# A change to a kernel

A Trainium2 kernel in raw Bass. Each change is traced through the code before it is run; then its result is given, and at the end why.

## The inputs

From the reference program:

~~~python
kernel_name = 'mk_conv_seq_d2_conv_nchw256_r2_78722a'
~~~

The reference program's inputs, by name, type and shape:

~~~text
x: float32 [16, 128, 32, 32]
L0_conv_ln1_g: float32 [128]
L0_conv_ln1_b: float32 [128]
L0_conv_qkv_w: float32 [384, 128]
L0_conv_qkv_b: float32 [384]
L0_conv_proj_w: float32 [128, 128]
L0_conv_proj_b: float32 [128]
L0_conv_rpb_table: float32 [225, 8]
L0_conv_ln2_g: float32 [128]
L0_conv_ln2_b: float32 [128]
L0_conv_w1: float32 [512, 128]
L0_conv_b1: float32 [512]
L0_conv_w2: float32 [128, 512]
L0_conv_b2: float32 [128]
L0_conv_rpi: int32 [64, 64]
L1_conv_in_w: float32 [128, 128, 1, 1]
L1_conv_in_b: float32 [128]
L1_conv_out_w: float32 [128, 128, 1, 1]
L1_conv_out_b: float32 [128]
L1_conv_dilh_w: float32 [128, 1, 1, 7]
L1_conv_dilv_w: float32 [128, 1, 7, 1]
L1_conv_pyr_w: float32 [4, 32, 4, 3, 3]
L1_conv_pyr_b: float32 [4, 32]
L1_conv_fuse_w: float32 [128, 1, 1, 1]
L1_conv_fuse_b: float32 [128]
L1_conv_dw11_w: float32 [128, 1, 1, 1]
L1_conv_dw11_b: float32 [128]
L1_conv_cr_w: float32 [3, 128, 1, 3, 3]
L1_conv_cr_b: float32 [3, 128]
L1_conv_batt_w1: float32 [16, 128, 1, 1]
L1_conv_batt_b1: float32 [16]
L1_conv_batt_w2: float32 [5, 16, 1, 1]
L1_conv_batt_b2: float32 [5]
L1_conv_conv_w: float32 [128, 128, 1, 1]
L1_conv_conv_b: float32 [128]
L1_conv_fac_w: float32 [128, 128, 1, 1]
L1_conv_fac_b: float32 [128]
L1_conv_fgm_w1: float32 [128, 128, 1, 1]
L1_conv_fgm_b1: float32 [128]
L1_conv_fgm_w2: float32 [128, 128, 1, 1]
L1_conv_fgm_b2: float32 [128]
L1_conv_fgm_alpha: float32 [128, 1, 1]
L1_conv_fgm_beta: float32 [128, 1, 1]
L1_conv_fgm_boost: float32 [128, 1, 1]
L1_conv_vis_w: float32 [1, 128, 3, 3]
L1_conv_vis_b: float32 [1]
L1_conv_base_weights: float32 [5]
~~~

## The kernel

This version passes the check below. Parts that the changes do not touch are left out, as marked.

~~~python
from contextlib import ExitStack
import numpy as np
import concourse.bass as bass
from concourse import mybir
F32 = mybir.dt.float32
I32 = mybir.dt.int32
ALU = mybir.AluOpType
ACT = mybir.ActivationFunctionType
AX = mybir.AxisListType
IMAGES, C, SIDE = 16, 128, 32
TOK = SIDE * SIDE
P = 128
CH = TOK // P
HALF = TOK // 2
WS, HEADS = 8, 8
WT = WS * WS
HD = C // HEADS
WIN = TOK // WT
PAIRS = WIN // 2
# ... lines 20 to 107 left out
def swin_conv_kernel(nc, x, cols, rows, mats, cons, rel_index, out):
    with ExitStack() as ctx:
# ... lines 110 to 138 left out
        rel_bias = sb("rel_bias", HEADS * WT)
        boost = sb("boost", CH, C)
        base = sb("base", ROUTES)
        dc_b2 = sb("dc_b2", P)
        tiny = sb("tiny", 8)
        x_in = sb("x_in", TOK)
        xw = sb("xw", TOK)
        attn_out = xw
        xT = sb("xT", CH, C)
        x1T = xT
        resT = sb("resT", CH, C)
        nT = sb("nT", CH, C)
        nC = sb("nC", TOK)
        qC, kC = sb("qC", TOK), sb("kC", TOK)
        k_heads = sb("k_heads", WIN, HEADS, WT)
        hidden = k_heads[:, 0:8].rearrange("p a h k -> p (a h k)").rearrange("p (f t) -> p f t", f=FC)
        v_pair = sb("v_pair", WIN, HP, 2, HD)
        score = sb("score", 2, HEADS, WT)
        prob = sb("prob", 2, HEADS * WT)
        probT = sb("probT", 2, HP, P)
# ... lines 159 to 165 stand in the diff
        hv, py = sb("hv", SIDE, SIDE), sb("py", SIDE, SIDE)
        xs = sb("xs", TOK)
        xe, xo = sb("xe", TOK), sb("xo", TOK)
        fft = sb("fft", 4, TOK)
        fa, fb, fc, fd = (fft[:, k] for k in range(4))
        relu = fb
        edge_half, edge = sb("edge_half", 256), sb("edge", SIDE, SIDE)
        axis_part = sb("axis_part", SIDE, SIDE)
        edge_cut = axis_part
        y_out = sb("y_out", TOK)
        sums = sb("sums", 4)
        vec = sb("vec", 16)
        batt_wide = sb("batt_wide", P)
        route = sb("route", 4, ROUTES)
        cr_scaled = sb("cr_scaled", 3, 9)
        cr_bias = sb("cr_bias", 3)
        mix = sb("mix", 8)
        bank = [ctx.enter_context(nc.psum_tensor(f"bank{i}", [P, HALF], F32)) for i in range(8)]
        loaded = sem("loaded")
        weights_raw_used = sem("weights_raw_used")
# ... lines 186 to 268 left out
        w_sb = sem("w_sb")
        r2_ps = sem("r2_ps")
        ge_sb = sem("ge_sb")
        go_sb = sem("go_sb")
# ... lines 273 to 290 left out
        hv_sb = sem("hv_sb")
        py_sb = sem("py_sb")
        part_sb = sem("part_sb")
        part_added = sem("part_added")
        gated_sb = sem("gated_sb")
        mixed_sb = sem("mixed_sb")
        relu_sb = sem("relu_sb")
        out_ps = sem("out_ps")
        out_sb = sem("out_sb")
        def grid(ap):
            return ap.rearrange("p (h w) -> p h w", w=SIDE)
        def natural_windows(ap, a):
            return ap.rearrange("p (a r b s) -> p a b r s", a=4, r=WS, b=4)[:, a]
        def windows(ap, a):
            return ap[:, 256 * a:256 * a + 256].rearrange("p (b r s) -> p b r s", b=4, r=WS)
        xs_hw = xs.rearrange("p (w h) -> p h w", w=SIDE)
        act_in = act[:, PAD:PAD + SIDE, PAD:PAD + SIDE]
        DVE_HEADS, ACT_HEADS = range(0, 5), range(5, HEADS)
        def head_mask(h):
            at = CONS["head_mask"][0] + h
# ... lines 311 to 317 stand in the diff
            sp.dma_start(cons_sb[:], cons).then_inc(loaded, 16)
            sp.dma_start(mats_sb[:], mats).then_inc(loaded, 16)
            sp.dma_start(cols_sb[:], cols).then_inc(loaded, 16)
            sp.dma_start(rows_sb[:], rows.broadcast_to([P, NROWS])).then_inc(loaded, 16)
            sp.dma_start(k_heads[:, 0:8].rearrange("p a h k -> p (a h k)").bitcast(I32),
                         rel_index.broadcast_to([P, WT * WT])).then_inc(loaded, 16)
            sp.dma_start(x_in[:], x[0]).then_inc(x_loaded, 16)
            def load(i):
                sp.wait_ge(xw_ready, i)
                sp.dma_start(x_in[:], x[i]).then_inc(x_loaded, 16)
            def store(n):
                sp.wait_ge(out_sb, 2 * n + 2)
                sp.dma_start(out[n], y_out[:]).then_inc(stored, 16)
            load(1)
            with sp.Fori(0, IMAGES - 2) as n:
                load(n + 2)
                store(n)
            store(IMAGES - 2)
            store(IMAGES - 1)
            sp.wait_ge(stored, 16 * IMAGES)
        @block.tensor
        def _(pe):
# ... lines 340 to 349 left out
            oh = [k_heads[:, 8:16].rearrange("p a h k -> p (a h k)"), fft[:].rearrange("p a t -> p (a t)")]
# ... lines 351 to 359 left out
            def turn4(dst, src, k):
                for c in range(4):
                    at = (4 * k + c) * P
                    last = pe.transpose(dst[:, c * P:(c + 1) * P], src[:, at:at + P], ident)
                return last
            def multiply4(dst, src, k, weights, first=None):
                for c in range(4):
                    at = (4 * k + c) * P
                    rhs = first if first is not None and at == 0 else weights
                    last = pe.matmul(dst[:, c * P:(c + 1) * P], src[:, at:at + P], rhs, start=True, stop=True)
# ... lines 370 to 381 left out
            def queries_keys(i):
                for k in range(2):
                    pe.wait_ge(xT_sb, 2 * i + k + 1)
                    pe.wait_ge(nC_sb, 2 * i + k + 1)
                    pe.matmul(bank[k][:], w_qkv[:, 0:C], nC[:, HALF * k:HALF * k + HALF],
                              start=True, stop=True).then_inc(q_ps, 1)
                for k in range(2):
                    pe.matmul(bank[2 + k][:], w_qkv[:, C:2 * C], nC[:, HALF * k:HALF * k + HALF],
                              start=True, stop=True).then_inc(k_ps, 1)
            def v(i):
                wv = w_qkv[:, 2 * C:3 * C].rearrange("p (g e d) -> p e g d", g=HP, e=2)
                for k in range(2):
                    pe.wait_ge(q_sb, 2 * i + k + 1)
                    for w in range(8):
                        t = nC[:, (8 * k + w) * WT:(8 * k + w + 1) * WT]
# ... lines 397 to 400 left out
            def scores(i, j):
# ... lines 402 to 409 left out
                for e in range(2):
                    w = 2 * j + e
                    last = pe.matmul(bank[2 + j % 2][64 * e:64 * e + 64, :], qC[:, w * WT:(w + 1) * WT],
                                     k_heads[:, w].rearrange("p h k -> p (h k)"), start=True, stop=True)
# ... lines 414 to 438 left out
            def n2_transposes(i, k):
                pe.wait_ge(n2T_sb, 2 * i + k + 1)
                pe.wait_ge(pT_sb, 8 * i + 8)
                pe.wait_ge(o_sb, 2 * i + 2)
                turn4(bank[k], nT_flat, k).then_inc(n2T_ps, 1)
            def mlp(i):
                def up(t):
                    k, f = divmod(t, FC)
                    b = (2, 3, 0, 1, 2, 3, 1, 2)[t]
                    if t < 2:
                        pe.wait_ge(x1_sb, 2 * i + t + 1)
                    elif t < 4:
                        pe.wait_ge(n2C_sb, 2 * i + t - 1)
                    else:
                        pe.wait_ge(up_sb, 8 * i + (1, 2, 4, 5)[t - 4])
                    pe.wait_ge(n2C_sb, 2 * i + k + 1)
                    pe.matmul(bank[b][:], w_up[:, f * P:(f + 1) * P], nC[:, HALF * k:HALF * k + HALF],
                              start=True, stop=True).then_inc(up_ps, 1)
                def down(k):
                    b = (0, 3)[k]
                    pe.wait_ge(up_sb, 8 * i + 4 + 4 * k)
                    for c in range(4):
                        pe.matmul(bank[b][:, c * P:(c + 1) * P], x1T[:, 4 * k + c], ident, is_transpose=True,
                                  start=(c == 0), stop=False)
                    for f in range(FC):
# ... lines 464 to 470 stand in the diff
                up(7)
                down(1)
            def in_conv(n):
                for k in range(2):
                    pe.wait_ge(xm_sb, 2 * n + k + 1)
                    pe.wait_ge(bo_sb, 2 * n)
                    pe.matmul(bank[4 + k][:], mat("in"), xm[:, HALF * k:HALF * k + HALF],
                              start=True, stop=True).then_inc(in_ps, 1)
            def tap(rows0, nrows, dil, t):
                y, x_ = rows0 + PAD + (t // 3 - 1) * dil, PAD + (t % 3 - 1) * dil
                return act[:, y:y + nrows, x_:x_ + SIDE]
            def edge_conv(n):
                pe.wait_ge(act_sb, 2 * n + 2)
                pe.wait_ge(out_sb, 2 * n)
                for t in range(9):
                    for q in range(4):
                        last = pe.matmul(bank[7][32 * q:32 * q + 32, 0:256], w_vis[:, t], tap(8 * q, 8, 1, t),
                                         start=(t == 0), stop=(t == 8))
                last.then_inc(edge_ps, 1)
            def gap_products(n):
# ... lines 491 to 509 left out
            def pyramid(n, k, taps):
                pe.wait_ge(act_sb, 2 * n + 2)
                for t in taps:
# ... lines 513 to 515 left out
                if taps[-1] == 8:
# ... lines 517 to 567 left out
            def last_even(n):
                for k in range(2):
                    pe.wait_ge(te_sb, 2 * n + k + 1)
                    multiply4(bank[6 + k], fc, k, con("idft_h")).then_inc(be_ps, 1)
            def last_odd(n):
                for k in range(2):
                    pe.wait_ge(to_sb, 2 * n + k + 1)
                    multiply4(bank[4 + k], fd, k, con("idft_h")).then_inc(bo_ps, 1)
            def out_conv(n):
                for k in range(2):
                    pe.wait_ge(relu_sb, n + 1)
                    pe.wait_ge(be_sb, 2 * n + k + 1)
                    pe.matmul(bank[6 + k][:], mat("out"), relu[:, HALF * k:HALF * k + HALF],
                              start=True, stop=True).then_inc(out_ps, 1)
            def conv_early(n, j):
                if j == 0:
                    pyramid(n, 1, range(0, 4))
                elif j == 1:
                    pyramid(n, 1, range(4, 9))
                elif j == 2:
                    dft_rows(n)
                elif j == 3:
# ... lines 590 to 601 stand in the diff
                elif j == 2:
# ... lines 603 to 612 stand in the diff
                queries_keys(i)
                v(i)
                scores(i, 0)
                scores(i, 1)
                for j in range(PAIRS):
                    prob_transposes(i, j)
                    if j + 2 < PAIRS:
                        scores(i, j + 2)
                    values(i, j)
# ... lines 622 to 628 stand in the diff
                x_transposes(i)
                edge_conv(n)
                gap_products(n)
                pyramid(n, 0, range(0, 3))
                n_transposes(i)
                mid_products(n)
                queries_keys(i)
                edge_spread(n)
                v(i)
                scores(i, 0)
                scores(i, 1)
                pyramid(n, 0, range(3, 9))
                for j in range(PAIRS):
                    if j == PAIRS - 1:
                        project(i, 0)
                    conv_early(n, j)
                    prob_transposes(i, j)
                    if j + 2 < PAIRS:
                        scores(i, j + 2)
                    conv_late(n, j)
                    values(i, j)
# ... lines 650 to 656 stand in the diff
                in_conv(n)
                edge_conv(n)
                gap_products(n)
                pyramid(n, 0, range(0, 9))
                mid_products(n)
                edge_spread(n)
                for j in range(PAIRS):
                    conv_early(n, j)
                    conv_late(n, j)
                last_odd(n)
                out_conv(n)
            swin_only(0)
            with pe.Fori(0, IMAGES - 1) as n:
                both(n, n + 1)
            conv_only(IMAGES - 1)
        @block.vector
        def _(dve):
            dve.memset(ones[:], 1.0)
            dve.memset(eps[:], LN_EPS)
            dve.memset(cut_bias[:], 1.3)
            dve.memset(y_out[:, P:2 * P], 0.0)
            dve.wait_ge(loaded, 16 * LOADS)
            index = k_heads[:, 0:8].rearrange("p a h k -> p (a h k)").bitcast(I32)
            oh = [k_heads[:, 8:16].rearrange("p a h k -> p (a h k)"), fft[:].rearrange("p a t -> p (a t)")]
# ... lines 681 to 685 left out
            dve.tensor_scalar(fuse_bias[:], col("pyr_b"), col("fuse_w"), col("fuse_b"), ALU.mult, ALU.add)
            dve.tensor_scalar(two_b1[:], row("fgm_b1"), 2.0, None, ALU.mult)
            dve.tensor_scalar(dc_b2[:], row("fgm_b2"), float(TOK), None, ALU.mult)
            for g in range(CH):
                at = CONS["high"][0] + g
                dve.tensor_scalar(boost[:, g], row("boost"), cons_sb[:, at:at + 1], 1.0, ALU.mult, ALU.add)
            dve.tensor_reduce(tiny[:, 0:1], row("base"), AX.X, ALU.max)
            dve.drain()
            dve.tensor_scalar(base[:], row("base"), tiny[:, 0:1], None, ALU.subtract).then_inc(setup_z, 1)
            dve.wait_ge(fold_ps, 1)
            scale = float(HD) ** -0.5
            dve.tensor_scalar(fold_b[:, 0:1], bank[0][:, 0:1], col("q_b"), scale, ALU.add, ALU.mult)
            dve.tensor_scalar(fold_b[:, 1:2], bank[0][:, 1:2], col("k_b"), None, ALU.add)
            dve.tensor_scalar(fold_b[:, 2:3], bank[0][:, 2:3], col("v_b"), None, ALU.add)
            dve.tensor_tensor(fold_b[:, 3:3 + FC], bank[0][:, 3:3 + FC],
                              cols_sb[:, COLS["b1"][0]:COLS["b1"][0] + FC], ALU.add)
            dve.drain()
            dve.tensor_scalar(y_out[:, 0:P], ones[:], fold_b[:, 2:3], None, ALU.mult)\
               .then_inc(v_wide_ready, 1)
            dve.tensor_scalar(w_qkv[:, 0:C], w_qkv[:, 0:C], col("ln1_g"), scale, ALU.mult, ALU.mult)
# ... lines 706 to 708 left out
            dve.tensor_reduce(tiny[:, 1:2], base[:], AX.X, ALU.add)
            dve.drain()
            dve.reciprocal(tiny[:, 2:3], tiny[:, 1:2])
            dve.drain()
            dve.tensor_scalar(base[:], base[:], tiny[:, 2:3], None, ALU.mult)
            dve.wait_ge(shift_ps, 1)
            dve.tensor_tensor(proj_shift[:], bank[1][:, 0:P], row("proj_b"), ALU.add)
            dve.wait_ge(rel_ps, 1)
            dve.tensor_copy(rel_bias[:], bank[2][:])
            dve.drain()
            dve.sem_inc(setup_dve, 1)
            def norm_stats(source, done, chunks=range(CH)):
                for c in chunks:
                    dve.bn_stats(stats[:, c], source(c))
                dve.drain()
# ... lines 724 to 726 left out
            def normalise(source, done, chunks=range(CH)):
                part = slice(chunks[0], chunks[-1] + 1)
                dve.reciprocal(rstd[:, part], std[:, part])
                dve.drain()
# ... lines 731 to 743 left out
            def keys(i):
                for k in range(2):
                    dve.wait_ge(k_ps, 2 * i + k + 1)
                    dve.wait_ge(kh_act, i)
                    dve.tensor_scalar(kC[:, HALF * k:HALF * k + HALF], bank[2 + k][:], fold_b[:, 1:2], None,
                                      ALU.add).then_inc(k_sb, 1)
            def key_heads(i):
                dve.drain()
                dve.wait_ge(down_ps, 2 * i)
                for h in DVE_HEADS:
                    last = dve.tensor_scalar(k_heads[:, :, h], kC.rearrange("p (w k) -> p w k", w=WIN),
                                             head_mask(h), None, ALU.mult)
                last.then_inc(kh_dve, 1)
            def bias_max(i, j):
# ... lines 758 to 760 left out
                dve.tensor_tensor(score[:, j % 2].rearrange("p h k -> p (h k)"), bank[2 + j % 2][:], rel_bias[:],
                                  ALU.add).then_inc(s_biased, 1)
                dve.drain()
                dve.tensor_reduce(row_max[:, j % 2], score[:, j % 2], AX.X, ALU.max).then_inc(s_max, 1)
            def row_sums(i, j):
                dve.wait_ge(s_exp, 8 * i + j + 1)
                dve.tensor_reduce(row_sum[:, j % 2], score[:, j % 2], AX.X, ALU.add)
                dve.drain()
                dve.reciprocal(row_inv[:, j % 2], row_sum[:, j % 2]).then_inc(s_inv, 1)
            def residual_stats(i, k):
                dve.wait_ge(proj_ps, 2 * i + k + 1)
                dve.wait_ge(res_sb, i + 1)
                dve.tensor_tensor(x1T[:, 4 * k:4 * k + 4].rearrange("p c d -> p (c d)"), bank[2 + k][:],
                                  resT[:, 4 * k:4 * k + 4].rearrange("p c d -> p (c d)"), ALU.add)\
                   .then_inc(x1_sb, 1)
                dve.drain()
# ... lines 777 to 780 left out
            def swin_out(i, k):
# ... lines 782 to 784 left out
                for a in range(2):
                    last = dve.tensor_scalar(natural_windows(xm[:], 2 * k + a), windows(bank[(0, 3)[k]][:], a),
                                             col("b2"), None, ALU.add)
                last.then_inc(xm_sb, 1)
            def gap(n):
                dve.wait_ge(act_sb, 2 * n + 2)
                dve.tensor_scalar(vec[:, 0:1], sums[:, 0:1], sums[:, 1:2], 1.0 / TOK, ALU.add, ALU.mult)\
                   .then_inc(gap_sb, 1)
            def attention_vectors(n):
                dve.wait_ge(gap_ps, n + 1)
                dve.wait_ge(abs_sb, n + 1)
                dve.tensor_scalar(vec[:, 1:2], bank[6][:, 0:1], col("fac_b"), None, ALU.add)
                dve.tensor_scalar(vec[0:BATT, 4:5], bank[6][0:BATT, 1:2], col("batt_b1")[0:BATT], 0.0,
                                  ALU.add, ALU.max)
                dve.drain()
                dve.tensor_scalar(vec[:, 2:3], vec[:, 1:2], -1.0, None, ALU.mult)
                dve.tensor_scalar(batt_wide[0:BATT], ones[0:BATT], vec[0:BATT, 4:5], None, ALU.mult)
                dve.drain()
                dve.tensor_tensor(vec[:, 3:4], vec[:, 1:2], vec[:, 2:3], ALU.max)
                dve.drain()
                dve.tensor_scalar(vec[:, 5:6], sums[:, 2:3], vec[:, 3:4], 1.0 / TOK, ALU.mult, ALU.mult)\
                   .then_inc(mid_sb, 1)
            def scaled_input(n):
                dve.wait_ge(mid_ps, n + 1)
                dve.tensor_tensor(route[:, 0], bank[6][:, 8:8 + ROUTES], row("batt_b2"), ALU.add)\
                   .then_inc(route_z, 1)
                dve.tensor_scalar(vec[:, 6:7], bank[6][:, 2:3], col("conv_b"), vec[:, 3:4], ALU.add, ALU.mult)
                dve.drain()
                dve.tensor_scalar(xs[:], xs[:], vec[:, 6:7], None, ALU.mult).then_inc(xs_sb, 1)
            def route_logits(n):
                dve.wait_ge(route_e, n + 1)
                dve.tensor_tensor(route[:, 2], route[:, 1], base[:], ALU.mult)
                dve.drain()
                dve.tensor_reduce(vec[:, 7:8], route[:, 2], AX.X, ALU.max)
                dve.drain()
                dve.tensor_scalar(route[:, 0], route[:, 2], vec[:, 7:8], None, ALU.subtract)\
                   .then_inc(route_d, 1)
            def route_weights(n):
                dve.wait_ge(route_f, n + 1)
                dve.tensor_reduce(vec[:, 8:9], route[:, 1], AX.X, ALU.add)
                dve.drain()
                dve.reciprocal(vec[:, 9:10], vec[:, 8:9])
                dve.drain()
                cw = route[:, 3]
                dve.tensor_scalar(cw, route[:, 1], vec[:, 9:10], None, ALU.mult)
                dve.drain()
                dve.wait_ge(py_sb, n)
                at = COLS["cr_w"][0]
                dve.tensor_tensor(cr_scaled[:], cols_sb[:, at:at + 27].rearrange("p (a t) -> p a t", a=3),
# ... lines 834 to 840 left out
                dve.drain()
                dve.tensor_tensor(mix[:, 4:5], cr_bias[:, 0:1], cr_bias[:, 1:2], ALU.add).then_inc(cw_sb, 1)
            def taps(n, which):
                for t in which:
                    a, k = divmod(t, 9)
                    src = (hor, ver)[a][:, k // 3:k // 3 + SIDE, k % 3:k % 3 + SIDE]
                    dve.drain()
                    if t == 9:
                        dve.wait_ge(axis_sb, 2 * n + 2)
                    if t == 0:
                        dve.wait_ge(axis_sb, 2 * n + 1)
                        dve.wait_ge(relu_sb, n)
                        last = dve.tensor_scalar(hv[:], src, cr_scaled[:, a, k:k + 1], mix[:, 4:5], ALU.mult, ALU.add)
                    else:
                        last = dve.scalar_tensor_tensor(hv[:], src, cr_scaled[:, a, k:k + 1], hv[:], ALU.mult,
                                                        ALU.add)
                    if t == 17:
                        last.then_inc(hv_sb, 1)
            def boosted(n):
                for k in range(2):
                    dve.wait_ge(w_ps, 2 * n + k + 1)
                    dve.wait_ge(t_ps, 2 * n + 2)
                    last = dve.tensor_tensor(fb[:, HALF * k:HALF * k + HALF], bank[6 + k][:],
                                             boost[:, 4 * k:4 * k + 4].rearrange("p g c -> p (g c)"), ALU.mult)
                last.then_inc(w_sb, 1)
# ... lines 866 to 871 stand in the diff
                    dve.tensor_tensor(fd[:, h], bank[4 + k][:], fb[:, h], ALU.mult).then_inc(go_sb, 1)
            def mix_input(n):
                dve.wait_ge(abs_sb, n + 1)
                dve.scalar_tensor_tensor(grid(xm[:]), act_in, mix[:, 0:1], grid(xm[:]), ALU.mult, ALU.add)
                dve.drain()
                dve.scalar_tensor_tensor(grid(xm[:]), xs_hw, mix[:, 3:4], grid(xm[:]), ALU.mult, ALU.add)\
                   .then_inc(xm_mixed, 1)
            def mixture(n):
                dve.wait_ge(gated_sb, n + 1)
                dve.wait_ge(mag_sb, n + 1)
# ... lines 882 to 892 stand in the diff
                keys(i)
                key_heads(i)
                bias_max(i, 0)
                bias_max(i, 1)
                for j in range(PAIRS):
                    row_sums(i, j)
                    if j + 2 < PAIRS:
                        bias_max(i, j + 2)
                residual_stats(i, 0)
                norm2(i, 0)
                residual_stats(i, 1)
                norm2(i, 1)
                swin_out(i, 0)
                swin_out(i, 1)
            def both(n, i):
                gap(n)
                norm1_stats(i)
                attention_vectors(n)
                norm1(i)
                scaled_input(n)
                keys(i)
                key_heads(i)
                route_logits(n)
                route_weights(n)
                mix_input(n)
                taps(n, range(0, SLOT_TAPS[0]))
                bias_max(i, 0)
# ... lines 920 to 928 stand in the diff
                norm2(i, 1)
                taps(n, range(SLOT_TAPS[PAIRS], 18))
                swin_out(i, 0)
                mixture(n)
                swin_out(i, 1)
            def conv_only(n):
                gap(n)
                attention_vectors(n)
                scaled_input(n)
                route_logits(n)
                route_weights(n)
# ... lines 940 to 945 stand in the diff
            swin_only(0)
            with dve.Fori(0, IMAGES - 1) as n:
                both(n, n + 1)
            conv_only(IMAGES - 1)
        @block.scalar
        def _(act_):
            act_.wait_ge(setup_z, 1)
            act_.activation(base[:], base[:], ACT.Exp).then_inc(setup_exp, 1)
            act_.wait_ge(setup_dve, 1)
            act_.wait_ge(zeroed, 1)
            def to_windows(i):
                act_.wait_ge(x_loaded, 16 * i + 16)
                act_.wait_ge(proj_ps, 2 * i)
                for a in range(4):
                    last = act_.activation(windows(xw[:], a), natural_windows(x_in[:], a), ACT.Copy)
                last.then_inc(xw_ready, 1)
            def x_copy(i):
                for k in range(2):
                    act_.wait_ge(xT_ps, 2 * i + k + 1)
                    act_.wait_ge(down_ps, 2 * i)
                    act_.activation(xT[:, 4 * k:4 * k + 4].rearrange("p c d -> p (c d)"), bank[k][:], ACT.Copy)\
                        .then_inc(xT_sb, 1)
            def deviation1(i):
                act_.wait_ge(ln1_var, i + 1)
                act_.activation(std[:], mv[:, :, 1], ACT.Sqrt, bias=eps[:]).then_inc(ln1_std, 1)
            def deviation2(i, k):
                act_.wait_ge(ln2_var, 2 * i + k + 1)
                act_.activation(std[:, 4 * k:4 * k + 4], mv[:, 4 * k:4 * k + 4, 1], ACT.Sqrt, bias=eps[:])\
                    .then_inc(ln2_std, 1)
            def copy(dst, src):
                return act_.activation(dst, src, ACT.Copy)
            def half(ap, k):
                return ap[:, HALF * k:HALF * k + HALF]
            def n_copy(i):
                for k in range(2):
                    act_.wait_ge(nT_ps, 2 * i + k + 1)
# ... lines 982 to 988 stand in the diff
                    act_.wait_ge(q_ps, 2 * i + k + 1)
                    act_.activation(qC[:, HALF * k:HALF * k + HALF], bank[k][:], ACT.Identity, bias=fold_b[:, 0:1])\
                        .then_inc(q_sb, 1)
            def key_heads(i):
                act_.wait_ge(k_sb, 2 * i + 2)
                act_.wait_ge(down_ps, 2 * i)
                for h in ACT_HEADS:
                    last = act_.activation(k_heads[:, :, h], kC.rearrange("p (w k) -> p w k", w=WIN), ACT.Copy,
                                           scale=head_mask(h))
                last.then_inc(kh_act, 1)
            def v_copy(i):
                for k in range(2):
                    act_.wait_ge(v_ps, 2 * i + k + 1)
                    for e in range(2):
                        dst = v_pair[64 * e:64 * e + 64, 8 * k:8 * k + 8, :, e].rearrange("p w g d -> p (w g) d")
                        src = bank[k][64 * e:64 * e + 64, :].rearrange("p (w d) -> p w d", d=HD)
                        last = act_.activation(dst, src, ACT.Copy)
                    last.then_inc(v_sb, 1)
            def exponent(i, j):
                act_.wait_ge(s_sub, 8 * i + j + 1)
                act_.activation(score[:, j % 2].rearrange("p h k -> p (h k)"),
                                score[:, j % 2].rearrange("p h k -> p (h k)"), ACT.Exp).then_inc(s_exp, 1)
            def prob_copy(i, j):
                act_.wait_ge(pT_ps, 8 * i + j + 1)
                act_.activation(probT[:, j % 2].rearrange("p g t -> p (g t)"), bank[0][:], ACT.Copy)\
                    .then_inc(pT_sb, 1)
            def attention_copy(i, k):
                act_.wait_ge(o_ps, 8 * i + 4 * k + 4)
                act_.activation(attn_out[:, HALF * k:HALF * k + HALF], bank[1][:], ACT.Copy).then_inc(o_sb, 1)
# ... lines 1018 to 1030 left out
            def magnitudes(n):
                act_.drain()
# ... lines 1033 to 1047 left out
                    act_.wait_ge(gated_sb, n)
                    act_.activation(edge[:, 16 * k:16 * k + 16], bank[6 + k].rearrange("p (h w) -> p h w", w=SIDE),
                                    ACT.Identity, bias=ones[:, 0:1]).then_inc(edge_sb, 1)
            def edge_cuts(n):
                act_.drain()
                act_.wait_ge(axis_sb, 2 * n + 2)
                act_.activation(edge_cut[:], edge[:], ACT.Identity, bias=cut_bias[:], scale=-0.3).then_inc(cut_sb, 1)
            def pyr_copy(n, k):
                act_.wait_ge(pyr_ps, 2 * n + k + 1)
                act_.wait_ge(py_sb, n)
                act_.activation(pyr[:, 1 + 16 * k:17 + 16 * k, 1:1 + SIDE],
                                bank[4 + k].rearrange("p (h w) -> p h w", w=SIDE), ACT.Identity, bias=fuse_bias[:],
                                scale=col("fuse_w")).then_inc(pyr_sb, 1)
            def pyr_tap(n, k):
                src = pyr[:, k // 3:k // 3 + SIDE, k % 3:k % 3 + SIDE]
                if k == 0:
                    act_.drain()
                    act_.wait_ge(gated_sb, n)
                    act_.wait_ge(cw_sb, n + 1)
                    act_.activation(py[:], src, ACT.Identity, bias=cr_bias[:, 2:3], scale=cr_scaled[:, 2, 0:1])\
                        .then_inc(part_sb, 1)
# ... lines 1069 to 1075 stand in the diff
            def rows_of(ps):
                return ps.rearrange("c (b a) -> c b a", a=SIDE)
            def square(dst, ps, k):
                to = dst.rearrange("c (h j w) -> c j h w", j=CH, w=4)[:, 4 * k:4 * k + 4]
                return act_.activation(to, ps.rearrange("c (j h w) -> c j h w", j=4, w=4), ACT.Square)
            def x2_copy(n):
                for k in range(2):
                    act_.wait_ge(x2_ps, 2 * n + k + 1)
                    copy(half(fa, k), bank[6 + k][:]).then_inc(x2_sb, 1)
            def row_spectrum_copy(n):
                for k in range(2):
                    act_.wait_ge(h_ps, 2 * n + k + 1)
                    copy(other_order(fb, k), rows_of(bank[4 + k])).then_inc(h_sb, 1)
            def spectrum_turn_copy(n):
                for k in range(2):
                    act_.wait_ge(t_ps, 2 * n + k + 1)
                    copy(half(fa, k), bank[6 + k][:]).then_inc(t_sb, 1)
            def r_even_copy(n):
                for k in range(2):
                    act_.wait_ge(r1_ps, 2 * n + k + 1)
# ... lines 1096 to 1113 left out
            def square_even(n):
                for k in range(2):
                    act_.wait_ge(be_ps, 2 * n + k + 1)
                    square(fa, bank[6 + k], k).then_inc(be_sb, 1)
            def square_odd(n):
                for k in range(2):
                    act_.wait_ge(bo_ps, 2 * n + k + 1)
                    square(fb, bank[4 + k], k).then_inc(bo_sb, 1)
            def magnitude(n):
                act_.wait_ge(sq_sb, n + 1)
                act_.activation(fa, fa, ACT.Sqrt).then_inc(mag_sb, 1)
            def rectify(n):
                act_.wait_ge(mixed_sb, n + 1)
                act_.activation(grid(relu), hv[:], ACT.Relu, bias=mix[:, 1:2]).then_inc(relu_sb, 1)
            def out_copy(n):
                for k in range(2):
                    act_.wait_ge(out_ps, 2 * n + k + 1)
                    act_.wait_ge(stored, 16 * n)
                    act_.activation(y_out[:, HALF * k:HALF * k + HALF], bank[6 + k][:], ACT.Identity,
                                    bias=col("out_b")).then_inc(out_sb, 1)
            def conv_early(n, j):
                if j == 0:
                    pyr_copy(n, 0)
                elif j == 2:
# ... lines 1138 to 1149 stand in the diff
                    x2_copy(n)
                elif j == 2:
# ... lines 1152 to 1161 stand in the diff
            def swin_only(i):
                to_windows(i)
                x_copy(i)
                deviation1(i)
                n_copy(i)
                queries(i)
                key_heads(i)
                v_copy(i)
                exponent(i, 0)
                exponent(i, 1)
                for j in range(PAIRS):
                    prob_copy(i, j)
                    if j + 2 < PAIRS:
                        exponent(i, j + 2)
                    if j == 4:
                        attention_copy(i, 0)
                deviation2(i, 0)
                attention_copy(i, 1)
                n2_copy(i, 0)
                deviation2(i, 1)
                n2_copy(i, 1)
                mlp_gelu(i)
            def both(n, i):
# ... lines 1185 to 1190 left out
                edge_sigmoid(n)
                route_sigmoid(n)
                queries(i)
                key_heads(i)
                route_exponent(n)
                v_copy(i)
                edge_copy(n)
                exponent(i, 0)
                exponent(i, 1)
                for j in range(PAIRS):
                    conv_early(n, j)
                    prob_copy(i, j)
                    if j == 4:
                        attention_copy(i, 0)
                    conv_late(n, j)
                    if j + 2 < PAIRS:
                        exponent(i, j + 2)
                    pyr_taps(n, j)
                deviation2(i, 0)
                attention_copy(i, 1)
# ... lines 1211 to 1216 stand in the diff
                rectify(n)
                out_copy(n)
            def conv_only(n):
                in_gelu(n)
                magnitudes(n)
                edge_sigmoid(n)
                route_sigmoid(n)
                route_exponent(n)
                edge_copy(n)
                for j in range(PAIRS):
# ... lines 1227 to 1232 stand in the diff
                out_copy(n)
            swin_only(0)
            with act_.Fori(0, IMAGES - 1) as n:
                both(n, n + 1)
            conv_only(IMAGES - 1)
        @block.gpsimd
        def _(pool):
            pool.memset(act[:], 0.0)
            for padded in (hor, ver, pyr):
                pool.memset(padded[:], 0.0)
            pool.memset(v_pair[:], 0.0)
            pool.drain()
            pool.sem_inc(zeroed, 1)
            pool.wait_ge(setup_dve, 1)
            def residual_in(i):
                pool.wait_ge(xT_sb, 2 * i + 2)
                pool.sem_inc(pool_turns)
                pool.wait_ge(x1_sb, 2 * i)
                pool.sem_inc(pool_turns)
                pool.tensor_tensor(resT[:], xT[:], proj_shift[:].unsqueeze(1).broadcast_to([P, CH, C]), ALU.add)\
                    .then_inc(res_sb, 1)
            def less_max(i, j):
                pool.wait_ge(s_max, 8 * i + j + 1)
                pool.sem_inc(pool_turns)
                pool.tensor_tensor(score[:, j % 2], score[:, j % 2],
                                   row_max[:, j % 2].unsqueeze(2).broadcast_to([P, HEADS, WT]), ALU.subtract)\
                    .then_inc(s_sub, 1)
# ... lines 1260 to 1271 left out
            def axis_conv(n, a, offsets):
                dst, name = ((hor, "dilh"), (ver, "dilv"))[a]
                body = dst[:, 1:1 + SIDE, 1:1 + SIDE]
                for off in offsets:
# ... lines 1276 to 1290 left out
                    pool.drain()
                    pool.tensor_scalar(axis_part[part], of, weight, 1.0, ALU.mult, ALU.mult)
                    pool.drain()
                    last = pool.tensor_tensor(body[part], body[part], axis_part[part], ALU.add)
# ... lines 1295 to 1305 left out
                                   two[:, :, 31:16:-1].unsqueeze(3).broadcast_to([P, 2, 15, 2]), op)
                return pool.tensor_tensor(d[:, 0, :, 0:2], two[:, :, 0:17:16], two[:, :, 0:17:16], op)
            def even_odd(n):
                pool.wait_ge(xs_sb, n + 1)
                pool.sem_inc(pool_turns)
                pool.wait_ge(r2_ps, 2 * n)
                pool.sem_inc(pool_turns)
                mirrored(xe[:], ALU.add).then_inc(xe_sb, 1)
                mirrored(xo[:], ALU.subtract).then_inc(xo_sb, 1)
            def even_bias(n):
                pool.wait_ge(r1_sb, 2 * n + 2)
                pool.sem_inc(pool_turns)
                f = fc.rearrange("p (g c) -> p g c", g=CH)
                pool.tensor_tensor(f, f, two_b1[:].unsqueeze(1).broadcast_to([P, CH, C]), ALU.add)
            def even_product(n):
                pool.wait_ge(w_sb, 2 * n + 2)
                pool.sem_inc(pool_turns)
                pool.drain()
                pool.tensor_tensor(fc, fc, fb, ALU.mult).then_inc(ge_sb, 1)
            def add_part(n, k):
# ... lines 1326 to 1332 stand in the diff
            def gate_pyramid(n):
                pool.wait_ge(cut_sb, n + 1)
                pool.sem_inc(pool_turns)
                pool.wait_ge(xm_mixed, n + 1)
                pool.sem_inc(pool_turns)
                pool.tensor_tensor(py[:], py[:], edge_cut[:], ALU.mult)
                pool.drain()
                pool.tensor_tensor(py[:], py[:], grid(xm[:]), ALU.add).then_inc(pyramid_gated, 1)
            def gate_axes(n):
                pool.wait_ge(hv_sb, n + 1)
                pool.sem_inc(pool_turns)
                pool.wait_ge(edge_sb, 2 * n + 2)
                pool.sem_inc(pool_turns)
                pool.tensor_tensor(hv[:], hv[:], edge[:], ALU.mult)
                pool.drain()
                pool.tensor_tensor(hv[:], hv[:], py[:], ALU.add).then_inc(gated_sb, 1)
            def square_sum(n):
                pool.wait_ge(be_sb, 2 * n + 2)
                pool.sem_inc(pool_turns)
                pool.wait_ge(bo_sb, 2 * n + 2)
                pool.sem_inc(pool_turns)
                pool.tensor_tensor(fa, fa, fb, ALU.add).then_inc(sq_sb, 1)
            def swin_only(i):
                residual_in(i)
                less_max(i, 0)
                less_max(i, 1)
                for j in range(PAIRS):
                    normalise(i, j)
                    if j + 2 < PAIRS:
                        less_max(i, j + 2)
            def both(n, i):
                residual_in(i)
                axis_conv(n, 0, OFFSETS)
                even_odd(n)
                axis_conv(n, 1, OFFSETS[:2])
                less_max(i, 0)
# ... lines 1369 to 1385 stand in the diff
            def conv_only(n):
                axis_conv(n, 0, OFFSETS)
                even_odd(n)
                axis_conv(n, 1, OFFSETS)
                add_part(n, 1)
                add_part(n, 2)
                even_bias(n)
                even_product(n)
                for k in range(3, 9):
                    add_part(n, k)
                gate_pyramid(n)
                square_sum(n)
                gate_axes(n)
            swin_only(0)
            with pool.Fori(0, IMAGES - 1) as n:
                both(n, n + 1)
            conv_only(IMAGES - 1)
def kernel(**inputs):
    import concourse.bacc as bacc
    from concourse.bass_utils import run_bass_kernel_spmd
# ... lines 1406 to 1448 left out
    arrays = {
        "x_dram": np.ascontiguousarray(a["x"].reshape(IMAGES, C, TOK)),
# ... lines 1451 to 1459 left out
    args.append(nc.dram_tensor("out_dram", (IMAGES, C, TOK), F32, kind="ExternalOutput").ap())
# ... lines 1461 to 1464 left out
~~~

## The check

Each version is built for the chip and then run in the instruction-level simulator with its race detector on. The run must end, and the outputs must be finite and agree with the reference within bounds. A version can fail by a data race, a semaphore race, a deadlock, NaN or inf, wrong values, a read of memory that it has not written, or a refusal by the build. The simulator fills memory that was never written with NaN and refuses most reads of bytes that still belong to an earlier tile.

## Change 1, to the kernel above

~~~diff
--- before.py
+++ after.py
@@ -159,7 +159,8 @@
         stats, mv = sb("stats", CH, 6), sb("mv", CH, 2)
         std, rstd = sb("std", CH), sb("rstd", CH)
         row_max, row_sum, row_inv = sb("row_max", 2, HEADS), sb("row_sum", 2, HEADS), sb("row_inv", 2, HEADS)
-        parts = (kC, nC)
+        parts = (kC, nC, kC, nC, kC, k_heads[:, 14:16].rearrange("p w h k -> p (w h k)"), kC,
+                 k_heads[:, 14:16].rearrange("p w h k -> p (w h k)"), kC)
         xm = sb("xm", TOK)
         act = sb("act", SP, SP)
         hor, ver, pyr = sb("hor", S1, S1), sb("ver", S1, S1), sb("pyr", S1, S1)
@@ -311,7 +312,7 @@
             return cons_sb[:, at:at + 1]
         block = ctx.enter_context(nc.Block())
         LOADS = 5
-        PYR_TAPS = (0, 0, 2, 3, 4, 6, 7, 8, 9)
+        PYR_TAPS = (0, 0, 2, 3, 3, 4, 5, 5, 6, 9)
         SLOT_TAPS = (1, 2, 4, 6, 7, 8, 9, 10, 11)
         @block.sync
         def _(sp):
@@ -464,7 +465,10 @@
                         last = pe.matmul(bank[b][:], w_down[:, f * P:(f + 1) * P],
                                          hidden[:, f, HALF * k:HALF * k + HALF], start=False, stop=(f == FC - 1))
                     last.then_inc(down_ps, 1)
-                for t in range(6):
+                for t in range(3):
+                    up(t)
+                n2_transposes(i, 1)
+                for t in range(3, 6):
                     up(t)
                 down(0)
                 up(6)
@@ -590,12 +594,10 @@
                     r_even(n)
                 elif j == 4:
                     r_odd(n)
-                elif j == 5:
+                elif j == 6:
                     inverse_odd(n)
-                elif j == 6:
+                elif j == 7:
                     turn_odd(n)
-                elif j == 7:
-                    last_even(n)
             def conv_late(n, j):
                 if j == 1:
                     x2_conv(n)
@@ -603,10 +605,12 @@
                     turn_spectrum(n)
                 elif j == 3:
                     dft_columns(n)
-                elif j == 4:
+                elif j == 5:
                     inverse_even(n)
-                elif j == 5:
+                elif j == 6:
                     turn_even(n)
+                elif j == 7:
+                    last_even(n)
             def swin_only(i):
                 x_transposes(i)
                 n_transposes(i)
@@ -622,7 +626,6 @@
                 project(i, 0)
                 project(i, 1)
                 n2_transposes(i, 0)
-                n2_transposes(i, 1)
                 mlp(i)
             def both(n, i):
                 in_conv(n)
@@ -650,7 +653,6 @@
                 last_odd(n)
                 project(i, 1)
                 n2_transposes(i, 0)
-                n2_transposes(i, 1)
                 mlp(i)
                 out_conv(n)
             def conv_only(n):
@@ -866,6 +868,7 @@
                 dve.drain()
                 dve.tensor_tensor(fb[0:1, 0:C], fb[0:1, 0:C], dc_b2[0:1], ALU.add).then_inc(w_sb, 1)
             def odd_product(n):
+                dve.drain()
                 for k in range(2):
                     h = slice(HALF * k, HALF * k + HALF)
                     dve.wait_ge(r2_ps, 2 * n + k + 1)
@@ -882,11 +885,10 @@
                 dve.scalar_tensor_tensor(hv[:], grid(fa), mix[:, 2:3], hv[:], ALU.mult, ALU.add)\
                    .then_inc(mixed_sb, 1)
             def conv_slot(n, j):
-                taps(n, range(SLOT_TAPS[j], SLOT_TAPS[j + 1]))
-                if j == 3:
+                if j == 4:
                     boosted(n)
-                if j == 4:
                     odd_product(n)
+                taps(n, range(SLOT_TAPS[j] + 1, SLOT_TAPS[j + 1]))
             def swin_only(i):
                 norm1_stats(i)
                 norm1(i)
@@ -920,9 +922,10 @@
                 bias_max(i, 1)
                 for j in range(PAIRS):
                     row_sums(i, j)
-                    conv_slot(n, j)
+                    taps(n, range(SLOT_TAPS[j], SLOT_TAPS[j] + 1))
                     if j + 2 < PAIRS:
                         bias_max(i, j + 2)
+                    conv_slot(n, j)
                 residual_stats(i, 0)
                 norm2(i, 0)
                 residual_stats(i, 1)
@@ -940,6 +943,7 @@
                 mix_input(n)
                 taps(n, range(0, SLOT_TAPS[0]))
                 for j in range(PAIRS):
+                    taps(n, range(SLOT_TAPS[j], SLOT_TAPS[j] + 1))
                     conv_slot(n, j)
                 taps(n, range(SLOT_TAPS[PAIRS], 18))
                 mixture(n)
@@ -982,7 +986,6 @@
                     copy(half(nC, k), bank[2 + k][:]).then_inc(nC_sb, 1)
             def n2_copy(i, k):
                 act_.wait_ge(n2T_ps, 2 * i + k + 1)
-                act_.wait_ge(py_sb, i)
                 copy(half(nC, k), bank[k][:]).then_inc(n2C_sb, 1)
             def queries(i):
                 for k in range(2):
@@ -1069,7 +1072,7 @@
                     return
                 if k > 2:
                     act_.wait_ge(part_added, 8 * n + k - 2)
-                act_.activation(grid(parts[k % 2]), src, ACT.Copy, scale=cr_scaled[:, 2, k:k + 1])\
+                act_.activation(grid(parts[k][:, 0:TOK]), src, ACT.Copy, scale=cr_scaled[:, 2, k:k + 1])\
                     .then_inc(part_sb, 1)
             def other_order(dst, k):
                 return dst.rearrange("c (a b) -> c b a", b=SIDE)[:, 16 * k:16 * k + 16]
@@ -1138,12 +1141,10 @@
                     row_spectrum_copy(n)
                 elif j == 3:
                     r_even_copy(n)
-                elif j == 5:
+                elif j == 6:
                     inverse_odd_copy(n)
-                elif j == 6:
+                elif j == 7:
                     turn_odd_copy(n)
-                elif j == 7:
-                    square_even(n)
             def conv_late(n, j):
                 if j == 1:
                     pyr_copy(n, 1)
@@ -1152,10 +1153,12 @@
                     spectrum_turn_copy(n)
                 elif j == 3:
                     edge_cuts(n)
-                elif j == 4:
+                elif j == 5:
                     inverse_even_copy(n)
-                elif j == 5:
+                elif j == 6:
                     turn_even_copy(n)
+                elif j == 7:
+                    square_even(n)
             def pyr_taps(n, j):
                 for k in range(PYR_TAPS[j], PYR_TAPS[j + 1]):
                     pyr_tap(n, k)
@@ -1211,6 +1214,7 @@
                 n2_copy(i, 0)
                 square_odd(n)
                 deviation2(i, 1)
+                pyr_taps(n, PAIRS)
                 n2_copy(i, 1)
                 magnitude(n)
                 mlp_gelu(i)
@@ -1227,6 +1231,7 @@
                     conv_early(n, j)
                     conv_late(n, j)
                     pyr_taps(n, j)
+                pyr_taps(n, PAIRS)
                 square_odd(n)
                 magnitude(n)
                 rectify(n)
@@ -1326,7 +1331,7 @@
                 pool.drain()
                 pool.wait_ge(part_sb, 9 * n + k + 1)
                 pool.sem_inc(pool_turns)
-                pool.tensor_tensor(py[:], py[:], grid(parts[k % 2]), ALU.add).then_inc(part_added, 1)
+                pool.tensor_tensor(py[:], py[:], grid(parts[k][:, 0:TOK]), ALU.add).then_inc(part_added, 1)
                 if k == 8:
                     pool.drain()
                     pool.sem_inc(py_sb, 1)
@@ -1369,17 +1374,17 @@
                 less_max(i, 1)
                 for j in range(PAIRS):
                     normalise(i, j)
+                    if j + 2 < PAIRS:
+                        less_max(i, j + 2)
                     if j < 3:
                         axis_conv(n, 1, OFFSETS[2 + j:3 + j])
                     elif j == 4:
                         even_bias(n)
                         even_product(n)
-                    if j + 2 < PAIRS:
-                        less_max(i, j + 2)
-                    if j > 1:
-                        add_part(n, j - 1)
-                add_part(n, 7)
-                add_part(n, 8)
+                    else:
+                        add_part(n, (1, 0, 2, 3, 4)[j - 3])
+                for k in range(5, 9):
+                    add_part(n, k)
                 gate_pyramid(n)
                 square_sum(n)
                 gate_axes(n)
~~~

### Trace

1. The diff in order.
   - `parts`: nine entries; kC for even k, nC for 1 and 3, k_heads windows 14:16 for 5 and 7.
   - `PYR_TAPS`: (0,0,2,3,3,4,5,5,6,9), with a new call at index PAIRS.
   - `mlp`: `n2_transposes(i, 1)` sits between up(2) and up(3), banks 0 to 3.
   - PE `conv_early`/`conv_late`: the inverse_even, inverse_odd, turn_even and turn_odd stages are a slot later; last_even stays at j=7 but moves from `conv_early` to `conv_late`.
   - DVE: drain in `odd_product`; `boosted` and `odd_product` both at j=4; the first tap of a slot precedes `bias_max`.
   - ACT: `n2_copy` loses `wait_ge(py_sb, i)`; copies are shifted like PE; taps 6 to 8 come late.
   - Pool: `less_max` is earlier; `add_part` is respread.

2. Shapes. `k_heads[:, 14:16]` has 2*8*64 = 1024 elements per partition, which is TOK, so `grid` gives 32 by 32. The operand is SBUF F32, legal for ACT and Pool. No allocation is added.

3. Counts. ACT taps: j=1 gives 0,1; j=2 gives 2; j=4 gives 3; j=5 gives 4; j=7 gives 5; index 8 gives 6,7,8. That is each of nine once, so `part_sb` gains 9 per n. Pool: j=3 adds part 1, j=5, 6, 7 add 2, 3, 4, and the tail adds 5 to 8. The tuple entry 0 belongs to j=4, which takes the elif. `part_added` gains 8 per n. DVE taps: slots give 1; 2,3; 4,5; 6; 7; 8; 9; 10; then 11 to 17, with tap 0 earlier. All 18 occur once.

4. Is any part buffer overwritten before Pool reads it? Tap k>2 waits `part_added >= 8n+k-2`, meaning add k-2 is done. Tap 3 (nC) follows add 1, tap 4 (kC) add 2, tap 6 add 4, tap 7 (k_heads) add 5, tap 8 add 6. Tap 5 opens a fresh buffer. Every reuse distance is two, so the wait covers it.

5. Can tap 5 overwrite keys that `scores` still reads? Windows 14 and 15 are read by `scores(i, 7)`, issued on PE at j=5. ACT issues tap 5 at j=7 after `prob_copy(i, 7)`, which waits `pT_ps >= 8i+8`. Those transposes follow scores 7 on PE, and the Trainium skill states that matmuls complete in program order. `hidden` covers windows 0:8 only, so GELU and the down matmuls do not meet parts 5 and 7.

6. Next image: who holds off `key_heads` from windows 14:16 while part 7 is read? DVE ends the previous trip with `mixture`, whose `wait_ge(gated_sb, n+1)` is met by `gate_axes`, after Pool's drain and adds. DVE `keys` and `key_heads` come after that. ACT's heads wait `k_sb` from those DVE keys, so its writes are ordered too. The same chain covers kC.

7. Removed wait. `n2_copy(i, 0)` writes nC, last used as part 3. Is add 3 certain by then? Tap 5, earlier on ACT at j=7, waits `part_added >= 8n+3`, the completion of add 3. No later part uses nC. For `swin_only(0)` there are no parts. `pyr_copy` keeps its own `py_sb` wait and `route_weights` keeps its one for cr_scaled, so those hazards do not rely on the removed line.

8. MLP banks. up(0) goes to bank 2 after `x1_sb 2i+1`, up(1) to bank 3 after `x1_sb 2i+2`, up(2) to bank 0 after `n2C_sb 2i+1`, when the copy out of bank 0 is done. `n2_transposes(i, 1)` writes bank 1 after `o_sb 2i+2`, the last attention read. up(3) writes bank 1 after `n2C_sb 2i+2`. The first ups read nC half 0 while `n2_copy(i, 1)` writes half 1, which are disjoint.

9. Could this ordering lock? ACT runs deviation2(0), attention_copy(1), n2_copy(0), square_odd, deviation2(1), taps 6 to 8, n2_copy(1), magnitude, mlp_gelu. attention_copy(1) feeds project(1), then residual_stats(1) supplies x1 and the variance. n2_copy(0) needs only n2_transposes(0). PE up(0) to up(2) need no GELU result, since only t>=4 waits `up_sb`. n2_copy(1) needs n2_transposes(1), which PE reaches after up(2). square_odd needs `last_odd`, which precedes project(1). No cycle appears.

10. Pool and ACT coupling. At j=3 add 1 needs tap 1 (ACT j=1). ACT tap 3 at j=4 needs that add. Pool j=4: less_max(6) needs bias_max(6), which DVE now issues before boosted. Then even_product waits `w_sb 2n+2`, from DVE boosted, fed by turn_spectrum (PE 2 late) and dft_columns (3 late). odd_product needs r_odd (PE 4 early). Pool j=5: normalise(5), less_max(7), add 2; ACT tap 4 after exponent(7) waits add 2. Pool 6 add 3 needs tap 3; Pool 7 add 4 needs tap 4; tap 5 at ACT j=7 waits add 3. Tail adds 5 to 8 alternate with taps 5 to 8, none of which requires a later Pool gate. `magnitude` follows tap 8, so `square_sum` can be reached. These all advance.

11. FFT stages. The old order was inverse_even, inverse_odd, turn_even, turn_odd, last_even; the new slots 5L, 6E, 6L, 7E, 7L keep it on both PE and ACT. The bodies of the inverse stages are left out. Boosted's reads of banks 6 and 7 are complete before `ge_sb`, via `w_sb`, if inverse_even waits it as before; odd_product's reads precede `go_sb`. The bodies did not change, and no new stage enters between dft_columns and inverse_even on PE.

12. DVE neighbours. Previously taps with a drain separated boosted's row-0 add into fb from odd_product's read. Now they are adjacent, and the added `dve.drain()` restores that separation. Each tap starts with its own drain for hv. bias_max after a tap touches score and row_max, not hv. Tap 9 at j=6 waits `axis_sb 2n+2`, and Pool ends that axis at j=2.

13. Pool neighbours. normalise then less_max now touch each other as in `swin_only`; the score slot is refilled by bias_max, and less_max waits for `s_max`, which bias_max raises after the refill. add_part begins with a drain, and even_product drains after even_bias. `edge_cuts` at ACT 3 late waits the axis finished at Pool j=2, after less_max(4), which needs scores(4) from PE j=2 and bias_max from DVE j=2, all available.

14. conv_only. Pool adds 1 and 2, then the even product, then 3 to 8. Tap 3 waits add 1, tap 4 add 2, tap 5 at j=7 add 3, behind even_product, whose inputs come by slot 4. Taps 6 to 8 precede square_odd, and their adds need nothing from it.

15. Weighing. No fault was found on a printed line. The riskiest access is the nC overwrite in `n2_copy` without the `py_sb` wait, closed by tap 5's `wait_ge(part_added, 8n+3)`. Next is part 5 in k_heads, closed by `pT_ps >= 8i+8`. The hidden waits of the shifted FFT stages leave slight doubt. The forecast is a pass.

Verdict before the run: it passes the check (chance of passing: 86 in 100).

### Result

The version passed the check.

## Why change 1 passed

A near version failed with a data race:

~~~text
RaceCondition: Single-core race (core 0)
READ(fft) without proper synchronization with prior op WRITE(fft) which is DVE instruction #221, but this READ is only synchronized with DVE instructions through #220.
Prior Instruction I-1899 : DVE TensorTensor out=[dt.float32@fft_set+1024:[[4096, 1], [1, 128]]] in=[dt.float32@fft_set+1024:[[4096, 1], [1, 128]], dt.float32@dc_b2_set:[[128, 1], [1, 128]]] op=AluOpType.add  update:S[w_sb]++1
[cut]
~~~

From that version to this one:

~~~diff
--- before.py
+++ after.py
@@ -869,4 +869,5 @@
                 dve.tensor_tensor(fb[0:1, 0:C], fb[0:1, 0:C], dc_b2[0:1], ALU.add).then_inc(w_sb, 1)
             def odd_product(n):
+                dve.drain()
                 for k in range(2):
                     h = slice(HALF * k, HALF * k + HALF)
@@ -986,5 +987,4 @@
             def n2_copy(i, k):
                 act_.wait_ge(n2T_ps, 2 * i + k + 1)
-                act_.wait_ge(py_sb, i)
                 copy(half(nC, k), bank[k][:]).then_inc(n2C_sb, 1)
             def queries(i):
~~~

The place most easily broken is the move of `boosted(n)` to directly before `odd_product(n)` at `j == 4`. `boosted` ends with a DVE add into `fb[0:1, 0:C]`. The first multiply of `odd_product` reads `fb[:, h]` with h starting at 0, so it reads that row. Its `dve.wait_ge(r2_ps, 2 * n + k + 1)` waits for PE and does not order the DVE add.

In the passing kernel `boosted` sat at `j == 3` and `odd_product` at `j == 4`, with `taps` between them, and each tap begins with `dve.drain()`. This version restores that order with the added `dve.drain()`.

The near version lacked the drain. Its message names the prior write, DVE #221, the add of `dc_b2` into `fft`, and says the reader is synchronized only through #220. The reader's line is cut; it is likely the first multiply of `odd_product`. The deciding rule comes from the message, and the Trainium skill's VectorE page agrees: consecutive DVE instructions without a wait do not make a read after a write safe.

The near version also kept `act_.wait_ge(py_sb, i)` in `n2_copy(i, 0)`. By the code, with i = n+1 that wait needs add 8, hence tap 8, which ACT issues only afterwards in `pyr_taps(n, PAIRS)`. That would be a deadlock (not run as such: the race was reported first). Taking the wait out removes it.

On a chip. No chip run of this version is shown, and a pass in the simulator leaves that open.

The trace in hindsight. The forecast was right. Step 12 decided it: it saw that the fb add and its read became adjacent and named the new drain. Step 6 is false in "DVE ends the previous trip with `mixture`": `both` ends with `swin_out(i, 1)`, which follows `mixture`; the ordering it argues still holds, since the next trip's `keys` comes after both. Step 15 ranked the `n2_copy` access riskiest, while the failure actually seen was the one in step 12. Step 7 justified removing the `py_sb` wait but did not see that keeping it would lock ACT. Step 11 rested on left-out bodies of the inverse stages, and step 13 on the left-out `normalise`; the result settles these doubts for the simulator only.

To carry over. When stages are moved so that two VectorE helpers become neighbours, check whether the drain between them lived in the code that used to separate them. When the producers of a semaphore move later on an in-order queue, check every earlier wait on that queue that depends on them.
